# A change to a kernel

A Trainium2 kernel in raw Bass. Each change is traced through the code before it is run; then its result is given, and at the end why.

## The inputs

From the reference program:

~~~python
kernel_name = 'mk_seq_preln_d2_jaxref_r8_c53f82'
~~~

The reference program's inputs, by name, type and shape:

~~~text
L0_attn_x: float32 [2, 1024, 256]
L0_attn_Wq: float32 [256, 256]
L0_attn_Wk: float32 [256, 256]
L0_attn_Wv: float32 [256, 256]
L0_attn_Wo: float32 [256, 256]
L0_ffn_weight: float32 [256, 256]
L0_ffn_gamma: float32 [256]
L0_ffn_beta: float32 [256]
L0_ffn_ln_weight: float32 [256]
L0_ffn_ln_bias: float32 [256]
L1_attn_W_Q: float32 [16, 256, 128]
L1_attn_W_K: float32 [16, 256, 128]
L1_attn_W_V: float32 [16, 256, 128]
L1_attn_W_O: float32 [16, 128, 256]
L1_attn_b_Q: float32 [16, 128]
L1_attn_b_K: float32 [16, 128]
L1_attn_b_V: float32 [16, 128]
L1_attn_b_O: float32 [256]
L1_ffn_gate_weight: float32 [64, 256]
L1_ffn_Wg: float32 [64, 176, 256]
L1_ffn_Wu: float32 [64, 176, 256]
L1_ffn_Wd: float32 [64, 256, 176]
L1_ffn_Sg: float32 [352, 256]
L1_ffn_Su: float32 [352, 256]
L1_ffn_Sd: float32 [256, 352]
~~~

## The kernel

This version passes the check below. Parts that the changes do not touch are left out, as marked.

~~~python
from contextlib import ExitStack
import numpy as np
import concourse.bass as bass
from concourse import mybir
F32 = mybir.dt.float32
F16 = mybir.dt.float16
BF16 = mybir.dt.bfloat16
U32 = mybir.dt.uint32
ALU = mybir.AluOpType
ACT = mybir.ActivationFunctionType
AX = mybir.AxisListType
ds = bass.ds
P = 128
B, S, D = 2, 1024, 256
T = B * S
NT = T // P
BT = S // P
DC = D // P
H = 16
DH0 = D // H
DH1 = 128
EPS = 1e-5
THETA = 10000.0
E, M, C = 64, 176, 96
MH = M // 2
K, NG, TG = 6, 8, 3
GS = E // NG
MS = 352
NMS = MS // MH
NEG = -1e30
ZD = 6
STOP = None
def constants():
    inv = THETA ** (-np.arange(0, DH0, 2, dtype=np.float32) / DH0)
    ang = np.arange(S, dtype=np.float32)[:, None] * inv[None, :].astype(np.float32)
    cos = np.repeat(np.cos(ang), 2, axis=1).astype(np.float32)
    sin = np.repeat(np.sin(ang), 2, axis=1).astype(np.float32)
    sin[:, 0::2] *= -1
    rope = np.stack([cos, sin], 1).reshape(BT, P, 2, DH0).transpose(1, 0, 2, 3)
    ident = np.eye(P, dtype=np.float32)
    mask = np.where(np.arange(P)[:, None] >= np.arange(P)[None, :], 0.0, NEG).astype(np.float32)
    before = (np.arange(P)[:, None] < np.arange(P)[None, :]).astype(np.float32)
# ... lines 43 to 47 left out
def build(nc, t_in, out):
    g = Prog()
    with ExitStack() as ctx:
        def sb(name, shape, dt=F32, c=ctx):
            return c.enter_context(nc.sbuf_tensor(name, shape, dt))
        made = {}
        def sem(name):
            if name not in made:
                made[name] = ctx.enter_context(nc.semaphore(name))
            return made[name]
        g.sb, g.sem, g.t = sb, sem, t_in
        g.bank = [ctx.enter_context(nc.psum_tensor(f"bank{i}", [P, 2, 512], F32)) for i in range(4)]
        g.x = sb("x", [P, NT, D])
        g.xT = sb("xT", [P, DC, T])
        g.identf = sb("identf", [P, P])
        g.identh = sb("identh", [P, P], F16)
        g.identb = sb("identb", [P, P], BF16)
        g.maskb = sb("maskb", [P, P], BF16)
        g.rstd = sb("rstd", [P, NT])
        g.zero = sb("zero", [P, E * C * D // P // ZD])
        g.xrows = nc.dram_tensor("slot_rows", (E * C, D), F32, kind="Internal").ap()
        g.orows = nc.dram_tensor("expert_rows", (E * C, D), F32, kind="Internal").ap()
        g.s_zero, g.s_memset = sem("zeros_landed"), sem("zeros_ready")
        g.mean = sb("mean", [P, NT])
        load(nc, g)
# ... lines 73 to 80 stand in the diff
        with ExitStack() as c1:
            ffn_weights(nc, g, c1)
            norm(nc, g, "n1", "ffn")
            l0_ffn(nc, g)
        if STOP == "ffn0":
            return finish(nc, g, out)
        norm(nc, g, "n2", None)
        with ExitStack() as c2:
            l1_buffers(nc, g, c2)
            for b in range(B):
                attention(nc, g, "a1", b, 1)
                proj_out(nc, g, "o1", 1, b)
        if STOP == "att1":
            return finish(nc, g, out)
        moe(nc, g, out)
def finish(nc, g, out):
    s_out = g.sem("dbg_out")
    with nc.Block() as block:
        @block.sync
        def _(sp):
            sp.dma_start(out.rearrange("b (n p) d -> p (b n) d", p=P), g.x[:, :, :]).then_inc(s_out, 16)
            sp.wait_ge(s_out, 16)
def load(nc, g):
    s_x, s_c, s_v = g.sem("ld_x"), g.sem("ld_const"), g.sem("ld_cast")
    with ExitStack() as c:
        maskf = g.sb("maskf", [P, P], F32, c)
        with nc.Block() as block:
            @block.sync
            def _(sp):
                sp.dma_start(g.identf[:, :], g.t["c_ident"]).then_inc(s_c, 16)
                sp.dma_start(maskf[:, :], g.t["c_mask"]).then_inc(s_c, 16)
                sp.dma_start(g.x[:, :, :], g.t["x"].rearrange("b (n p) d -> p (b n) d", p=P)).then_inc(s_x, 16)
                sp.wait_ge(g.s_memset, 1)
                zv = g.xrows.rearrange("(z p n) d -> z p (n d)", p=P, z=ZD)
                for z in range(ZD):
                    sp.dma_start(zv[z], g.zero[:, :]).then_inc(g.s_zero, 16)
            @block.gpsimd
            def _(pool):
                pool.memset(g.zero[:, :], 0.0).then_inc(g.s_memset, 1)
            @block.vector
            def _(dve):
                dve.wait_ge(s_c, 32)
                dve.tensor_copy(g.identh[:, :], g.identf[:, :]).then_inc(s_v, 1)
                dve.tensor_copy(g.identb[:, :], g.identf[:, :]).then_inc(s_v, 1)
                dve.tensor_copy(g.maskb[:, :], maskf[:, :]).then_inc(s_v, 1)
                dve.wait_ge(s_x, 16)
                dve.wait_ge(s_v, 3)
def norm(nc, g, tag, kind):
    s_st, s_ag, s_sq, s_ch = [g.sem(f"{tag}_{n}") for n in ("stats", "aggr", "sqrt", "chain")]
    s_xn, s_tr = g.sem(f"{tag}_xn"), g.sem(f"{tag}_tr")
    s_ev = [g.sem(f"{tag}_evac{i}") for i in range(2)]
    with ExitStack() as c:
# ... lines 133 to 140 left out
        with nc.Block() as block:
            def evac(eng, p):
                eng.wait_ge(s_tr, p + 1)
                for c_ in range(DC):
                    src = g.bank[p % 2][:, 0, c_ * 256:(c_ + 1) * 256]
                    dst = g.xT[:, c_, p * 256:(p + 1) * 256]
# ... lines 147 to 152 left out
                    elif kind == "ffn":
                        ins = eng.activation(dst, src, ACT.Identity, bias=g.lnb[:, c_:c_ + 1],
                                             scale=g.lnw[:, c_:c_ + 1])
# ... lines 156 to 159 left out
            def _(dve):
# ... lines 161 to 191 left out
                for t in range(NT):
                    dve.tensor_scalar(xn[:, t, :], g.x[:, t, :], g.mean[:, t:t + 1], g.rstd[:, t:t + 1],
                                      ALU.subtract, ALU.mult).then_inc(s_xn, 1)
# ... lines 195 to 197 left out
            def _(act):
                for lv in range(levels):
                    act.wait_ge(s_ch, 3 if lv == 0 else 11)
                    act.activation(sq[:, :], ve, ACT.Sqrt).then_inc(s_sq, 1)
                for p in range(0, NT // 2, 2):
                    evac(act, p)
            @block.tensor
            def _(pe):
                for p in range(NT // 2):
                    pe.wait_ge(s_xn, 2 * p + 2)
                    if p >= 2:
                        pe.wait_ge(s_ev[p % 2], p // 2)
                    for c_ in range(DC):
                        for j in range(2):
                            ins = pe.transpose(g.bank[p % 2][:, 0, (2 * c_ + j) * P:(2 * c_ + j + 1) * P],
# ... lines 213 to 225 stand in the diff
        rope = g.sb("rope", [P, BT, 2, DH0], F32, c)
        rot = [g.sb(f"rot{i}", [P, 2, 2 * D], F32, c) for i in range(2)]
        with nc.Block() as block:
            @block.sync
            def _(sp):
                sp.dma_start(w[:, :, :], g.t["wqkv0"].rearrange("(c p) n -> p c n", p=P)).then_inc(s_w, 16)
                sp.dma_start(rope[:, :, :, :], g.t["c_rope"]).then_inc(s_w, 16)
                sp.dma_start(g.wo0[:, :, :], g.t["wo0"].rearrange("(c p) n -> p c n", p=P)).then_inc(s_wo, 16)
                sp.wait_ge(s_wo, 16)
# ... lines 235 to 240 stand in the diff
                        pe.wait_ge(s_v, t - 1)
                    for half in range(2):
                        cols = slice(0, 512) if half == 0 else slice(512, 768)
                        for c_ in range(DC):
                            ins = pe.matmul(g.bank[2 * half + t % 2][:, 0, 0:cols.stop - cols.start],
                                            g.xT[:, c_, t * P:(t + 1) * P], w[:, c_, cols],
                                            start=(c_ == 0), stop=(c_ == DC - 1))
                    ins.then_inc(s_mm, 1)
# ... lines 249 to 261 stand in the diff
                    ps = g.bank[t % 2][:, 0, :]
                    r = rot[t % 2]
                    if t >= 2:
                        dve.wait_ge(s_lo, t - 1)
                    cs = rope[:, t % BT, 0, :].unsqueeze(1).to_broadcast([P, 2 * H, DH0])
                    dve.tensor_tensor(r[:, 0, :].rearrange("p (h d) -> p h d", d=DH0),
                                      ps.rearrange("p (h d) -> p h d", d=DH0), cs, ALU.mult)
                    for e in range(2):
                        sn = rope[:, t % BT, 1, e::2].unsqueeze(1).to_broadcast([P, 2 * H, DH0 // 2])
                        ins = dve.tensor_tensor(
                            r[:, 1, :].rearrange("p (h i two) -> p h i two", i=DH0 // 2, two=2)[:, :, :, e],
                            ps.rearrange("p (h i two) -> p h i two", i=DH0 // 2, two=2)[:, :, :, 1 - e],
                            sn, ALU.mult)
                    ins.then_inc(s_rot, 1)
                    if t >= 1:
                        low(t - 1)
# ... lines 278 to 283 stand in the diff
                    pool.tensor_tensor(r[:, 0, :], r[:, 0, :], r[:, 1, :], ALU.add).then_inc(s_add, 1)
            @block.scalar
# ... lines 286 to 297 stand in the diff
        if j < BT:
            steps.append(("scores", j))
        if j == BT:
            steps += [("ahead", k) for k in range(ahead)]
        if 1 <= j <= BT:
            steps.append(("turn", j - 1))
        if j >= 2:
            steps.append(("values", j - 2))
    return steps
def attention(nc, g, tag, b, layer):
    dh = DH1 if layer else DH0
    NCH = 6 if layer else 4
    GU = BT + NCH
# ... lines 311 to 314 left out
    s_ready, m_ready, e_ready, r_ready, t_ready, g_ready = \
        [g.sem(f"{tag}_{n}") for n in ("s_ready", "m_ready", "e_ready", "r_ready", "t_ready", "g_ready")]
    g_act, g_dve = g.sem(f"{tag}_g_act"), g.sem(f"{tag}_g_dve")
    t_dve, t_act = g.sem(f"{tag}_t_dve"), g.sem(f"{tag}_t_act")
    w_in = [g.sem(f"{tag}_w{i}") for i in range(2)]
# ... lines 320 to 326 left out
    with ExitStack() as c:
# ... lines 328 to 330 left out
        qT = [g.sb(f"{tag}{b}_q{i}", [rows, S], qdt, c) for i in range(2)]
        kT = [g.sb(f"{tag}{b}_k{i}", [rows, S], qdt, c) for i in range(2)]
        negm = g.sb(f"{tag}{b}_negm", [P, 2, BT], F32, c)
        rsum = g.sb(f"{tag}{b}_rsum", [P, 2, BT], F32, c)
        rinv = g.sb(f"{tag}{b}_rinv", [P, 2, BT], F32, c)
# ... lines 336 to 365 left out
        def prep_evac(eng, k, par, ps, h, is_act):
            cols = slice((k % 2) * 512, (k % 2 + 1) * 512)
            if layer and k >= 4:
                dst = g.vh[par][:, (k - 4) * 4:(k - 3) * 4, :].rearrange("p t d -> p (t d)")
                return eng.activation(dst, ps, ACT.Copy) if is_act else eng.tensor_copy(dst, ps)
            dst = (qT if k < 2 else kT)[par][:, cols]
            if not layer:
                scale = 1.0 if k < 2 else float(DH0) ** -0.5
# ... lines 374 to 377 left out
            scale = float(DH1) ** -0.5 if k < 2 else 1.0
# ... lines 379 to 381 left out
        with nc.Block() as block:
            if layer:
                @block.sync
                def _(sp):
                    def fetch(h, par, refill):
                        if refill:
                            sp.wait_ge(s_ready, (h + (N0 - 2)) * BT + 1)
                        sp.dma_start(g.wh[par][:, :, :], g.t["wqkv1"][ds(h, 1), :, :, :].rearrange(
                            "o p c n -> (o p) c n")).then_inc(w_in[par], 16)
                    fetch(0, 0, False)
                    fetch(1, 1, False)
                    with sp.Fori(1, H // 2) as pair:
                        fetch(pair * 2, 0, True)
                        fetch(pair * 2 + 1, 1, True)
            else:
                @block.gpsimd
                def _(pool):
                    def fetch(h, par, refill):
                        if refill:
                            pool.wait_ge(s_ready, (h + (N0 - 2)) * BT + 1)
                        src = g.qk[:, b * BT:(b + 1) * BT, :, :, :, :].rearrange("p t q h a d -> p t q (h a d)")
                        for a in range(2):
                            dst = g.qh[par][:, :, 0, a * 2 * DH0:(a + 1) * 2 * DH0]
                            pool.tensor_copy(dst, src[:, :, 0, ds(h * (2 * DH0), 2 * DH0)]).then_inc(w_in[par], 1)
                            dst = g.qh[par][:, :, 1, a * 2 * DH0:(a + 1) * 2 * DH0].rearrange(
                                "p t (r d) -> p t r d", r=2)
                            part = src[:, :, 1, ds(h * (2 * DH0) + a * DH0, DH0)]
                            pool.tensor_copy(dst, part.unsqueeze(2).to_broadcast([P, BT, 2, DH0])
                                             ).then_inc(w_in[par], 1)
# ... lines 411 to 416 left out
            def _(pe):
                if b == 0:
                    pe.nop().then_inc(t_ready, TC)
                    pe.nop().then_inc(g_ready, GU)
                pe.wait_ge(w_in[0], N0 // 2 * W1 + W1)
# ... lines 422 to 427 left out
                def head(eng, h, par, more):
                    for kind, j in steps_of(more):
                        if kind == "scores":
# ... lines 431 to 434 left out
                            eng.wait_ge(e_ready, (h + N0) * BT + (BT + j - 1))
                            ps = S_ps[j % 2]
                            for c4 in range(-(-n // 4)):
                                w_ = min(4, n - 4 * c4) * P
                                diag = c4 == i // 4
# ... lines 440 to 446 left out
                        elif kind == "turn":
                            eng.wait_ge(e_ready, (h + N0) * BT + (BT + j + 1))
# ... lines 449 to 466 left out
                        else:
                            u = g_use[kind, j]
                            if j == 0:
                                eng.wait_ge(w_in[1 - par], (h + N0) * (W1 // 2) + (W1 + par * W1 // 2))
# ... lines 471 to 473 left out
            def turned_copy(eng, is_act, h, j):
                for k in range(chunks[j]):
# ... lines 476 to 479 left out
                    if j >= 2:
                        eng.wait_ge(g_ready, (h + N0) * GU + (GU + g_use["values", j - 2] + 1))
                    else:
                        eng.wait_ge(g_ready, (h + N0) * GU + (g_use["values", BT - 2 + j] + 1))
                    w_ = min(4, blocks[j] - 4 * k) * P
                    dst = turned[j % 2][:, k * 512:k * 512 + w_]
                    src = T_ps[ch % 2][:, 0:w_]
                    ins = eng.activation(dst, src, ACT.Copy) if is_act else eng.tensor_copy(dst, src)
                    ins.then_inc(t_act if is_act else t_dve, 1)
            def chunk_out(eng, is_act, h, par, j):
                u = g_use["ahead", j]
                if (u % 2 == 0) == is_act:
                    eng.wait_ge(g_ready, (h + N0) * GU + (GU + u + 1))
                    prep_evac(eng, j, 1 - par, G_ps[u % 2], h + 1, is_act).then_inc(
                        g_act if is_act else g_dve, 1)
            def z_out(eng, is_act, h, par, j, more):
                u = values_use(j, more)
                if (u % 2 == 0) == is_act:
                    eng.wait_ge(g_ready, (h + N0) * GU + (GU + u + 1))
                    eng.wait_ge(r_ready, (h + N0) * BT + (j + 1))
                    t = blocks[j] - 1 + (0 if layer else b * BT)
                    dst = g.z[:, t, ds(h * dh, dh)]
                    src = G_ps[u % 2][:, 0:dh]
# ... lines 503 to 506 left out
                    ins.then_inc(g_act if is_act else g_dve, 1)
            @block.scalar
            def _(act):
                if b == 0:
                    act.nop().then_inc(e_ready, BT)
                    act.nop().then_inc(t_act, TC // 2)
# ... lines 513 to 515 left out
                def head(eng, h, par, more):
                    for kind, j in steps_of(more):
                        if kind == "scores":
                            eng.wait_ge(m_ready, (h + N0) * BT + (j + 1))
                            if j >= 2:
                                eng.wait_ge(t_ready, (h + N0) * TC + (TC + first[j - 1]))
                            else:
                                eng.wait_ge(t_ready, (h + N0) * TC + first[BT - 1 + j])
                            n = blocks[j] * P
                            eng.activation(probs[j % 2][:, 0:n],
                                           S_ps[j % 2].rearrange("p a n -> p (a n)")[:, 0:n], ACT.Exp,
                                           bias=negm[:, par, j:j + 1],
                                           accum_out=rsum[:, par, j:j + 1]).then_inc(e_ready, 1)
# ... lines 529 to 536 left out
            def _(dve):
                if b == 0:
                    dve.nop().then_inc(t_dve, TC // 2)
# ... lines 540 to 542 left out
                def head(eng, h, par, more):
                    for kind, j in steps_of(more):
                        if kind == "scores":
                            eng.wait_ge(s_ready, (h + N0) * BT + (j + 1))
                            n = blocks[j] * P
                            eng.tensor_reduce(negm[:, par, j:j + 1],
                                              S_ps[j % 2].rearrange("p a n -> p (a n)")[:, 0:n],
                                              AX.X, ALU.max, negate=True).then_inc(m_ready, 1)
                        elif kind == "turn":
                            turned_copy(eng, False, h, j)
                        elif kind == "values":
                            eng.wait_ge(e_ready, (h + N0) * BT + (BT + j + 1))
                            eng.reciprocal(rinv[:, par, j:j + 1], rsum[:, par, j:j + 1]).then_inc(r_ready, 1)
                            z_out(eng, False, h, par, j, more)
                        else:
                            chunk_out(eng, False, h, par, j)
                all_heads(dve, head)
def proj_out(nc, g, tag, layer, b=0):
    NC = H if layer else DC
    GR = -(-NC // 4)
    tiles = list(range(BT)) if layer else list(range(NT))
    w = g.wo1 if layer else g.wo0
# ... lines 565 to 571 stand in the diff
            def _(pe):
                def out(n):
                    pe.wait_ge(s_c, (N0 + n + 1) * GR)
                    if n >= 2:
                        pe.wait_ge(s_add, N0 + n - 1)
                    for k in range(NC):
                        ins = pe.matmul(g.bank[2 + n % 2][:, 0, 0:D], zT[n % 2][:, k, :], w[:, k, :],
# ... lines 579 to 584 stand in the diff
                            pe.wait_ge(s_c, N0 * GR + m - 1)
                        nk = min(4, NC - 4 * r)
                        for k in range(nk):
                            ins = pe.transpose(g.bank[m % 2][:, 0, k * P:(k + 1) * P],
                                               g.z[:, t, (4 * r + k) * P:(4 * r + k + 1) * P], g.identf[:, :])
                        ins.then_inc(s_t, 1)
                    if n:
                        out(n - 1)
                out(len(tiles) - 1)
            @block.vector
            def _(dve):
                def add(n):
                    t = b * BT + tiles[n] if layer else tiles[n]
# ... lines 598 to 602 left out
                for n, t in enumerate(tiles):
                    for r in range(GR):
# ... lines 605 to 609 left out
                        dst = zT[n % 2][:, 4 * r:4 * r + nk, :]
                        src = g.bank[m % 2][:, 0, 0:nk * P].rearrange("p (k q) -> p k q", k=nk)
                        if layer:
                            bv = g.bv[:, 4 * r:4 * r + nk].unsqueeze(2).to_broadcast([P, nk, P])
                            dve.tensor_tensor(dst, src, bv, ALU.add).then_inc(s_c, 1)
                        else:
                            dve.tensor_copy(dst, src).then_inc(s_c, 1)
# ... lines 617 to 622 stand in the diff
                    for n, t in enumerate(tiles):
                        pool.tensor_tensor(g.x[:, b * BT + t, :], g.x[:, b * BT + t, :], g.bo[:, :],
                                           ALU.add).then_inc(s_bo, 1)
def ffn_weights(nc, g, c1):
    g.wf = g.sb("wf", [P, DC, D], F32, c1)
    g.lnw = g.sb("lnw", [P, DC], F32, c1)
    g.lnb = g.sb("lnb", [P, DC], F32, c1)
    g.beta = g.sb("beta", [P, D], F32, c1)
    s_in, s_ch, s_ab, s_all = [g.sem(f"fw_{n}") for n in ("in", "chain", "absmax", "all")]
    s_sg = g.sem("fw_sign")
    with ExitStack() as c:
        w = g.sb("fw_w", [P, DC, D], F32, c)
        gam = g.sb("fw_gamma", [P, D], F32, c)
        am = g.sb("fw_am", [P, 2], F32, c)
        with nc.Block() as block:
            @block.sync
            def _(sp):
                sp.dma_start(w[:, :, :], g.t["ffn_w"].rearrange("(c p) n -> p c n", p=P)).then_inc(s_in, 16)
                sp.dma_start(gam[:, :], g.t["gamma"].partition_broadcast(P)).then_inc(s_in, 16)
                sp.dma_start(g.beta[:, :], g.t["beta"].partition_broadcast(P)).then_inc(s_in, 16)
                sp.dma_start(g.lnw[:, :], g.t["ln_w"]).then_inc(s_in, 16)
                sp.dma_start(g.lnb[:, :], g.t["ln_b"]).then_inc(s_in, 16)
            @block.vector
            def _(dve):
                dve.wait_ge(s_in, 80)
                dve.tensor_reduce(am[:, 0:1], w[:, :, :], AX.XY, ALU.max,
                                  apply_absolute_value=True).then_inc(s_ab, 1)
                dve.wait_ge(s_all, 1)
                dve.tensor_scalar(gam[:, :], gam[:, :], am[:, 1:2], None, ALU.mult).then_inc(s_ch, 1)
                dve.wait_ge(s_ch, 1)
                dve.wait_ge(s_sg, 1)
                dve.tensor_tensor(g.wf[:, :, :], g.wf[:, :, :],
                                  gam[:, :].unsqueeze(1).to_broadcast([P, DC, D]), ALU.mult).then_inc(s_ch, 1)
                dve.wait_ge(s_ch, 2)
            @block.gpsimd
            def _(pool):
                pool.wait_ge(s_ab, 1)
                pool.partition_all_reduce(am[:, 1:2], am[:, 0:1], P, bass.bass_isa.ReduceOp.max).then_inc(s_all, 1)
            @block.scalar
            def _(act):
                act.wait_ge(s_in, 80)
                act.activation(g.wf[:, :, :], w[:, :, :], ACT.Sign).then_inc(s_sg, 1)
def l0_ffn(nc, g):
    s_mm, s_bt, s_add = [g.sem(f"f0_{n}") for n in ("mm", "beta", "add")]
    with nc.Block() as block:
        @block.tensor
        def _(pe):
            for t in range(NT):
                if t >= 4:
                    pe.wait_ge(s_add, t - 3)
                for c_ in range(DC):
                    ins = pe.matmul(g.bank[t % 4][:, 0, 0:D], g.xT[:, c_, t * P:(t + 1) * P], g.wf[:, c_, :],
                                    start=(c_ == 0), stop=(c_ == DC - 1))
                ins.then_inc(s_mm, 1)
        @block.gpsimd
        def _(pool):
            for t in range(NT):
                pool.tensor_tensor(g.x[:, t, :], g.x[:, t, :], g.beta[:, :], ALU.add).then_inc(s_bt, 1)
        @block.vector
        def _(dve):
            for t in range(NT):
                dve.wait_ge(s_mm, t + 1)
                dve.wait_ge(s_bt, t + 1)
                dve.tensor_tensor(g.x[:, t, :], g.bank[t % 4][:, 0, 0:D], g.x[:, t, :], ALU.add).then_inc(s_add, 1)
def l1_buffers(nc, g, c2):
    g.wh = [g.sb(f"wh{i}", [P, DC, 3 * P], F32, c2) for i in range(2)]
    g.vh = [g.sb(f"vh{i}", [P, BT, P], F32, c2) for i in range(2)]
# ... lines 690 to 693 left out
    s_in, s_b = g.sem("l1_in"), g.sem("l1_bias")
    with nc.Block() as block:
        @block.sync
        def _(sp):
            for dst, name in ((g.bq, "b_Q"), (g.bk, "b_K"), (g.bv, "b_V")):
                sp.dma_start(dst[:, :], g.t[name]).then_inc(s_in, 16)
            sp.dma_start(g.bo[:, :], g.t["b_O"].partition_broadcast(P)).then_inc(s_in, 16)
            sp.dma_start(g.wo1[:, :, :], g.t["wo1"]).then_inc(s_in, 16)
            sp.wait_ge(s_in, 80)
        @block.vector
        def _(dve):
            dve.wait_ge(s_in, 80)
            dve.tensor_scalar(g.bq[:, :], g.bq[:, :], float(DH1) ** -0.5, None, ALU.mult).then_inc(s_b, 1)
            dve.wait_ge(s_b, 1)
# ... lines 708 to 725 left out
def router(nc, g, c):
# ... lines 727 to 729 left out
    before = g.sb("before", [P, P], F32, c)
# ... lines 731 to 752 left out
    s_in, s_ch, s_lg, s_ex, s_m, s_pos, s_w = [g.sem(f"r_{n}") for n in
                                              ("in", "chain", "logits", "exp", "mask", "pos", "weights")]
    s_gu, s_sil, s_h, s_dn, s_add, s_idx, s_sc, s_cst = [g.sem(f"r_{n}") for n in
                                                       ("gu", "silu", "h", "down", "add", "idx", "scatter", "const")]
    g.s_wgu = [g.sem(f"x_wgu{i}") for i in range(XB)]
    logits = g.bank[0].rearrange("p a n -> p (a n)").rearrange("p (t e) -> p t e", e=E)
    pos = g.bank[1].rearrange("p a n -> p (a n)").rearrange("p (t e) -> p t e", e=E)
    count = g.bank[0][:, 0, 0:E]
    NQ = T // 512
    with nc.Block() as block:
        @block.sync
        def _(sp):
            for dst, name in ((gate, "gate"), ):
                sp.dma_start(dst[:, :, :], g.t[name].rearrange("(c p) n -> p c n", p=P)).then_inc(s_in, 16)
            sp.dma_start(before[:, :], g.t["c_before"]).then_inc(s_in, 16)
            sp.dma_start(iota[:, :], g.t["c_iota"]).then_inc(s_in, 16)
            sp.dma_start(sgu[:, :, :], g.t["sgu"]).then_inc(s_w, 16)
            sp.dma_start(sd[:, :, :], g.t["sd"]).then_inc(s_w, 16)
            for e in range(XB):
                sp.dma_start(g.wgu[e][:, :, :], g.t["wgu"][e]).then_inc(g.s_wgu[e], 16)
                sp.dma_start(g.wd[e][:, :, :], g.t["wd"][e]).then_inc(g.s_wgu[e], 16)
        gu_steps = [(q, m) for q in range(NQ) for m in range(NMS)]
        @block.tensor
        def _(pe):
# ... lines 777 to 802 left out
            pe.matmul(count, onesb[:, :], cm[:, NT, :], start=True, stop=True).then_inc(s_pos, 1)
# ... lines 804 to 813 left out
        def _(act):
            act.wait_ge(s_ex, 1)
            act.activation(sc[:, :, :], tmp[:, :, :], ACT.Exp).then_inc(s_ex, 1)
            for n in range(len(gu_steps)):
                act.wait_ge(s_gu, n + 1)
                if n >= 2:
                    act.wait_ge(s_h, n - 1)
                act.activation(sg[n % 2][:, :], g.bank[2][0:MH, n % 2, :], ACT.Silu).then_inc(s_sil, 1)
        @block.vector
        def _(dve):
# ... lines 824 to 830 left out
            def shared(upto):
                nonlocal done
                while done < upto:
                    q, m = gu_steps[done]
                    dve.wait_ge(s_sil, done + 1)
                    dve.tensor_tensor(hT[:, m, q * 512:(q + 1) * 512], g.bank[3][0:MH, done % 2, :],
                                      sg[done % 2][:, :], ALU.mult).then_inc(s_h, 1)
# ... lines 838 to 913 left out
        def _(pool):
            pool.wait_ge(g.s_zero, 16 * ZD)
            pool.wait_ge(s_idx, 1)
            for t in range(NT):
                for k in range(K):
                    pool.indirect_dma_start(out=g.xrows, out_offset=bass.IndirectOffsetOnAxis(
                        ap=g.widx[:, k, t:t + 1], axis=0), in_=g.xn[:, t, :], in_offset=None,
                        bounds_check=E * C - 1, oob_is_err=False).then_inc(s_sc, 16)
            pool.wait_ge(s_sc, 16 * NT * K)
# ... lines 923 to 1050 left out
        def _(pool):
            for t in range(NT):
                if t >= NB:
                    pool.wait_ge(s_acc, K * (t - NB + 1))
                for k in range(K):
                    pool.indirect_dma_start(out=rows[t % NB][:, k, :], out_offset=None, in_=g.orows,
                                            in_offset=bass.IndirectOffsetOnAxis(ap=g.ridx[:, k, t:t + 1], axis=0),
                                            bounds_check=E * C - 1, oob_is_err=False).then_inc(s_g[t % NB], 16)
        @block.vector
        def _(dve):
            for t in range(NT):
                dve.wait_ge(s_g[t % NB], 16 * K * (t // NB + 1))
                for k in range(K):
                    if k:
                        dve.wait_ge(s_acc, K * t + k)
                    dve.scalar_tensor_tensor(g.x[:, t, :], rows[t % NB][:, k, :], g.wk[:, t, k:k + 1],
                                             g.x[:, t, :], ALU.mult, ALU.add).then_inc(s_acc, 1)
        @block.sync
        def _(sp):
            for t in range(NT):
                sp.wait_ge(s_acc, K * (t + 1))
                sp.dma_start(ov[:, t, :], g.x[:, t, :]).then_inc(s_st, 16)
            sp.wait_ge(s_st, 16 * NT)
# ... lines 1074 to 1111 left out
~~~

## The check

Each version is built for the chip and then run in the instruction-level simulator with its race detector on. The run must end, and the outputs must be finite and agree with the reference within bounds. A version can fail by a data race, a semaphore race, a deadlock, NaN or inf, wrong values, a read of memory that it has not written, or a refusal by the build. The simulator fills memory that was never written with NaN and refuses most reads of bytes that still belong to an earlier tile. The race detector takes semaphore waits and drains, with what follows from them, as order. Queue order serves between TensorE's matmuls and transposes, except in the row-tile case below; on another engine it does not order a compute instruction's write after an earlier compute instruction's read, whatever the distance. It also counts as data races, when nothing orders them, two engines on one PSUM bank and 32-partition quadrant, reads included; two matmuls from different row tiles of one tiling mode into one bank and quadrant; and two Pool instructions in which different Q7 cores both read or both write the same 16 partitions, the cores being counted from each operand's start partition. A wait on an engine's compute instruction covers its earlier compute instructions. Most reads of SBUF or PSUM bytes last written under another tensor's name are refused, padding included.

## Change 1, to the kernel above

~~~diff
--- before.py
+++ after.py
@@ -73,8 +73,7 @@
         norm(nc, g, "n0", None)
         with ExitStack() as c0:
             l0_qkv(nc, g, c0)
-            for b in range(B):
-                attention(nc, g, "a0", b, 0)
+            l0_attention(nc, g)
             proj_out(nc, g, "o0", 0)
         if STOP == "att0":
             return finish(nc, g, out)
@@ -213,13 +212,12 @@
                                                xn[:, 2 * p + j, c_ * P:(c_ + 1) * P], g.identf[:, :])
                     ins.then_inc(s_tr, 1)
 def l0_qkv(nc, g, c0):
-    g.qk = g.sb("qk_parts", [P, NT, 2, H, 2, DH0], F16, c0)
-    g.v0 = g.sb("v0", [P, NT, D], F32, c0)
-    g.z = g.sb("z0", [P, NT, D], F32, c0)
+    g.qk = g.sb("qk_parts", [P, B * H + 2, BT, 2, 2 * DH0], F16, c0)
+    g.v0 = g.sb("v0", [P, B * H, BT, DH0], F32, c0)
+    g.zl = g.sb("z_by_head", [P, B * H + 1, BT * DH0], F32, c0)
     g.wo0 = g.sb("wo0", [P, DC, D], F32, c0)
-    g.qh = [g.sb(f"qh{i}", [P, BT, 2, 4 * DH0], F16, c0) for i in range(2)]
     s_w, s_mm = g.sem("q0_w"), g.sem("q0_mm")
-    s_wo = g.sem("q0_wo")
+    s_wo, s_sw = g.sem("q0_wo"), g.sem("q0_scaled")
     s_rot, s_v, s_add, s_hi, s_lo = [g.sem(f"q0_{n}") for n in ("rot", "v", "add", "hi", "lo")]
     with ExitStack() as c:
         w = g.sb("wqkv0", [P, DC, 3 * D], F32, c)
@@ -235,6 +233,7 @@
             @block.tensor
             def _(pe):
                 pe.wait_ge(s_w, 32)
+                pe.wait_ge(s_sw, 1)
                 for t in range(NT):
                     if t >= 2:
                         pe.wait_ge(s_rot, t - 1)
@@ -249,13 +248,16 @@
             @block.vector
             def _(dve):
                 dve.wait_ge(s_w, 32)
+                dve.tensor_scalar(w[:, :, D:2 * D], w[:, :, D:2 * D], float(DH0) ** -0.5, None,
+                                  ALU.mult).then_inc(s_sw, 1)
                 def low(t):
                     dve.wait_ge(s_add, t + 1)
                     dve.wait_ge(s_hi, t + 1)
                     r = rot[t % 2][:, 0, :].rearrange("p (q h d) -> p q h d", q=2, h=H)
+                    hs = slice(t // BT * H, (t // BT + 1) * H)
                     for q in range(2):
-                        ins = dve.tensor_tensor(g.qk[:, t, q, :, 1, :], r[:, q], g.qk[:, t, q, :, 0, :],
-                                                ALU.subtract)
+                        part = g.qk[:, hs, t % BT, q, :]
+                        ins = dve.tensor_tensor(part[:, :, DH0:2 * DH0], r[:, q], part[:, :, 0:DH0], ALU.subtract)
                     ins.then_inc(s_lo, 1)
                 for t in range(NT):
                     dve.wait_ge(s_mm, t + 1)
@@ -278,6 +280,7 @@
                 low(NT - 1)
             @block.gpsimd
             def _(pool):
+                pool.memset(g.qk[:, B * H:B * H + 2, :, :, :], 0.0)
                 for t in range(NT):
                     pool.wait_ge(s_rot, t + 1)
                     r = rot[t % 2]
@@ -286,12 +289,263 @@
             def _(act):
                 for t in range(NT):
                     act.wait_ge(s_mm, t + 1)
-                    act.activation(g.v0[:, t, :], g.bank[2 + t % 2][:, 0, 0:D], ACT.Copy).then_inc(s_v, 1)
+                    hs = slice(t // BT * H, (t // BT + 1) * H)
+                    act.activation(g.v0[:, hs, t % BT, :], g.bank[2 + t % 2][:, 0, 0:D].rearrange(
+                        "p (h d) -> p h d", d=DH0), ACT.Copy).then_inc(s_v, 1)
                     act.wait_ge(s_add, t + 1)
                     r = rot[t % 2][:, 0, :].rearrange("p (q h d) -> p q h d", q=2, h=H)
                     for q in range(2):
-                        ins = act.activation(g.qk[:, t, q, :, 0, :], r[:, q], ACT.Copy)
+                        ins = act.activation(g.qk[:, hs, t % BT, q, 0:DH0], r[:, q], ACT.Copy)
                     ins.then_inc(s_hi, 1)
+def l0_attention(nc, g):
+    NH = B * H
+    R = 96
+    CH = 4
+    QW = S // CH
+    VW = 32
+    PRO_MISC, PRO_DVE, PRO_ACT = 10, 4, 6
+    names = ("st_ready", "e_ready", "s1_ready", "m_ready", "misc_ready", "misc_dve", "misc_act",
+             "pv_ready", "zt_out", "inv", "preset")
+    st_ready, e_ready, s1_ready, m_ready, misc_ready, misc_dve, misc_act, pv_ready, zt_out, s_inv, s_pre = \
+        [g.sem(f"a0_{n}") for n in names]
+    w_in = [g.sem(f"a0_w{i}") for i in range(2)]
+    v_in = g.sem("a0_v_in")
+    P0, ZT, MA, MB = 0, 4, 5, 6
+    with ExitStack() as c:
+        qT = [g.sb(f"a0_q{i}", [R, S], F16, c) for i in range(4)]
+        kT = [g.sb(f"a0_k{i}", [R, S], F16, c) for i in range(4)]
+        qh = [g.sb(f"a0_qh{i}", [P, BT, 2, R], F16, c) for i in range(2)]
+        vh = [g.sb(f"a0_vh{i}", [P, BT, VW], F32, c) for i in range(4)]
+        pT = [g.sb(f"a0_p{i}", [P, S], F32, c) for i in range(2)]
+        negm = [g.sb(f"a0_negm{i}", [P, BT], F16, c) for i in range(2)]
+        zts = [g.sb(f"a0_zt{i}", [P, QW], F32, c) for i in range(2)]
+        rinv = g.sb("a0_rinv", [P, 2, CH], F32, c)
+        ST = [g.bank[i].rearrange("p a n -> p (a n)") for i in range(2)]
+        S1 = g.bank[2]
+        zT = g.bank[3][:, 0, 0:QW]
+        misc = g.bank[3][:, 1, :]
+        def s1_place(t):
+            i = BT - 1 - t
+            return S1.rearrange("p a n -> p (a n)")[:, 0:(i + 1) * P] if i >= 4 else S1[:, t % 2, 0:(i + 1) * P]
+        s1_steps = [[0], [1], [2], [3], [4, 5], [6, 7], [], []]
+        def bodies(eng, body):
+            with eng.Fori(0, NH // 4) as i:
+                for s in range(4):
+                    body(i * 4 + s, s)
+        with nc.Block() as block:
+            @block.gpsimd
+            def _(pool):
+                for i in range(2):
+                    pool.memset(qh[i][:, :, :, 4 * DH0:R], 0.0).then_inc(s_pre, 1)
+                pool.wait_ge(s_pre, 2)
+                for i in range(2):
+                    pool.memset(qh[i][:, :, 1, 4 * DH0:4 * DH0 + 1], 1.0).then_inc(s_pre, 1)
+                for i in range(4):
+                    pool.memset(vh[i][:, :, DH0 + 1:VW], 0.0).then_inc(s_pre, 1)
+                    pool.memset(vh[i][:, :, DH0:DH0 + 1], 1.0).then_inc(s_pre, 1)
+                pool.memset(zts[1][:, :], 1.0).then_inc(zt_out, 1)
+                pool.wait_ge(s_pre, 12)
+                def fetch(m, s, v):
+                    for a in range(2):
+                        src = g.qk[:, ds(m, 1), :, 0, :].rearrange("p o t d -> p (o t) d")
+                        pool.tensor_copy(qh[s % 2][:, :, 0, a * 2 * DH0:(a + 1) * 2 * DH0], src
+                                         ).then_inc(w_in[s % 2], 1)
+                        src = g.qk[:, ds(m, 1), :, 1, a * DH0:(a + 1) * DH0].rearrange("p o t d -> p (o t) d")
+                        dst = qh[s % 2][:, :, 1, a * 2 * DH0:(a + 1) * 2 * DH0].rearrange("p t (r d) -> p t r d", r=2)
+                        pool.tensor_copy(dst, src.unsqueeze(2).to_broadcast([P, BT, 2, DH0])).then_inc(w_in[s % 2], 1)
+                    if v:
+                        src = g.v0[:, ds(m, 1), :, :].rearrange("p o t d -> p (o t) d")
+                        pool.tensor_copy(vh[s][:, :, 0:DH0], src).then_inc(v_in, 1)
+                for m in range(4):
+                    if m >= 2:
+                        pool.wait_ge(misc_ready, 4 * (m - 1))
+                    fetch(m, m, True)
+                with pool.Fori(1, NH // 4) as i:
+                    for s in range(4):
+                        pool.wait_ge(st_ready, (i * 4 + s) * BT - (3 * BT - 1))
+                        fetch(i * 4 + s, s, True)
+                for m in range(NH, NH + 2):
+                    pool.wait_ge(st_ready, (m - 3) * BT + 1)
+                    fetch(m, m % 4, False)
+            def turn_chunk(pe, k, s):
+                for j in range(4):
+                    ins = pe.matmul(misc[0:R, j * P:(j + 1) * P], qh[s % 2][:, (k % 2) * 4 + j, k // 2, :],
+                                    g.identh[:, :], start=True, stop=True)
+                ins.then_inc(misc_ready, 1)
+            def max_scores(pe, t, s):
+                i = BT - 1 - t
+                ps = s1_place(t)
+                for c4 in range(-(-(i + 1) // 4)):
+                    w_ = min(4, i + 1 - 4 * c4) * P
+                    diag = c4 == i // 4
+                    pe.matmul(ps[:, c4 * 512:c4 * 512 + w_], qT[s][:, i * P:(i + 1) * P],
+                              kT[s][:, c4 * 512:c4 * 512 + w_], start=True, stop=not diag)
+                    if diag:
+                        ins = pe.matmul(ps[:, i * P:(i + 1) * P], g.identb[:, :], g.maskb[:, :],
+                                        start=False, stop=True)
+                ins.then_inc(s1_ready, 1)
+            def max_rows(pe, half, s):
+                for j in range(4):
+                    i = (1 - half) * 4 + j
+                    t = BT - 1 - i
+                    ins = pe.matmul(misc[64:65, j * P:(j + 1) * P], negm[s % 2][:, t:t + 1], g.identh[:, :],
+                                    start=True, stop=True)
+                ins.then_inc(misc_ready, 1)
+            @block.tensor
+            def _(pe):
+                pe.nop().then_inc(pv_ready, BT)
+                for m in range(2):
+                    for k in range(4):
+                        if k == 0:
+                            pe.wait_ge(w_in[m], 4)
+                        if k in (1, 2):
+                            pe.wait_ge(misc_dve, 2 * m + k)
+                        elif k == 3 or m:
+                            pe.wait_ge(misc_act, 2 * m + (1 if k == 3 else 0))
+                        turn_chunk(pe, k, m)
+                pe.wait_ge(misc_act, 4)
+                pe.wait_ge(misc_dve, 4)
+                for t in range(BT):
+                    if t:
+                        pe.wait_ge(m_ready, t if t < 5 else t - 1)
+                    max_scores(pe, t, 0)
+                for half in range(2):
+                    pe.wait_ge(m_ready, 4 + 4 * half)
+                    if half:
+                        pe.wait_ge(misc_act, 5)
+                    max_rows(pe, half, 0)
+                def body(n, s):
+                    def values(k):
+                        pe.wait_ge(e_ready, n * BT + (BT + k + 1))
+                        if k == 0:
+                            pe.wait_ge(v_in, n + 1)
+                            pe.wait_ge(zt_out, n + 1)
+                        for q in range(k // 2, CH):
+                            lo = max(k * P, q * QW)
+                            hi = (q + 1) * QW
+                            ins = pe.matmul(zT[VW * q:VW * (q + 1), lo - q * QW:hi - q * QW], vh[s][:, k, :],
+                                            pT[k % 2][:, lo - k * P:hi - k * P], start=(k == 0),
+                                            stop=(k == min(2 * q + 1, BT - 1)), skip_group_check=True)
+                        ins.then_inc(pv_ready, 1)
+                    for k in range(BT):
+                        if k == 0:
+                            pe.wait_ge(misc_act, n * 4 + PRO_ACT)
+                        pe.wait_ge(e_ready, n * BT + (BT + k - 1))
+                        width = (BT - k) * P
+                        for c4 in range(-(-width // 512)):
+                            w_ = min(512, width - c4 * 512)
+                            ins = pe.matmul(ST[k % 2][:, c4 * 512:c4 * 512 + w_], kT[s][:, k * P:(k + 1) * P],
+                                            qT[s][:, k * P + c4 * 512:k * P + c4 * 512 + w_],
+                                            start=True, stop=c4 > 0)
+                            if c4 == 0:
+                                ins = pe.matmul(ST[k % 2][:, 0:P], g.maskb[:, :], g.identb[:, :],
+                                                start=False, stop=True)
+                        ins.then_inc(st_ready, 1)
+                        for t in s1_steps[k]:
+                            if t == 0:
+                                pe.wait_ge(misc_dve, n * 3 + (PRO_DVE - 1))
+                                pe.wait_ge(m_ready, n * BT + BT)
+                            else:
+                                pe.wait_ge(m_ready, n * BT + (BT + (t if t < 5 else t - 1)))
+                            max_scores(pe, t, (s + 1) % 4)
+                        if k < 4:
+                            if k == 0:
+                                pe.wait_ge(w_in[s % 2], n * 2 + (8 - 2 * (s % 2)))
+                            elif k < 3:
+                                pe.wait_ge(misc_dve, n * 3 + (PRO_DVE + k))
+                            else:
+                                pe.wait_ge(misc_act, n * 4 + (PRO_ACT + 1))
+                            turn_chunk(pe, k, s)
+                        if k == 4:
+                            pe.wait_ge(misc_act, n * 4 + (PRO_ACT + 2))
+                            pe.wait_ge(zt_out, n + 1)
+                            for half in range(2):
+                                ins = pe.transpose(misc[:, half * P:(half + 1) * P],
+                                                   zts[(s + 1) % 2][:, half * P:(half + 1) * P], g.identf[:, :])
+                            ins.then_inc(misc_ready, 1)
+                        if k == 5:
+                            pe.wait_ge(misc_dve, n * 3 + (PRO_DVE + 3))
+                            pe.wait_ge(m_ready, n * BT + (BT + 4))
+                            max_rows(pe, 0, s + 1)
+                        if k >= 1:
+                            values(k - 1)
+                        if k == 7:
+                            pe.wait_ge(misc_act, n * 4 + (PRO_ACT + 3))
+                            pe.wait_ge(m_ready, n * BT + (BT + 8))
+                            max_rows(pe, 1, s + 1)
+                    values(BT - 1)
+                bodies(pe, body)
+                pe.wait_ge(zt_out, NH + 1)
+                pe.wait_ge(misc_act, PRO_ACT + 4 * NH)
+                for half in range(2):
+                    ins = pe.transpose(misc[:, half * P:(half + 1) * P],
+                                       zts[1][:, half * P:(half + 1) * P], g.identf[:, :])
+                ins.then_inc(misc_ready, 1)
+            def chunk_out(eng, k, s, is_act):
+                dst = (qT if k < 2 else kT)[s][:, (k % 2) * 512:(k % 2 + 1) * 512]
+                if is_act:
+                    return eng.activation(dst, misc[0:R, :], ACT.Copy)
+                return eng.tensor_copy(dst, misc[0:R, :])
+            def rows_out(act, half, s):
+                cols = slice(512, 1024) if half == 0 else slice(0, 512)
+                return act.activation(qT[s][64:65, cols], misc[64:65, :], ACT.Copy)
+            @block.scalar
+            def _(act):
+                act.nop().then_inc(e_ready, BT)
+                for m in range(2):
+                    for k in (2, 3):
+                        act.wait_ge(misc_ready, 4 * m + k + 1)
+                        chunk_out(act, k, m, True).then_inc(misc_act, 1)
+                for half in range(2):
+                    act.wait_ge(misc_ready, 9 + half)
+                    rows_out(act, half, 0).then_inc(misc_act, 1)
+                def body(n, s):
+                    for k in range(BT):
+                        act.wait_ge(st_ready, n * BT + (k + 1))
+                        act.wait_ge(pv_ready, n * BT + (BT + k - 1))
+                        width = (BT - k) * P
+                        act.activation(pT[k % 2][:, 0:width], ST[k % 2][:, 0:width], ACT.Exp).then_inc(e_ready, 1)
+                        if k in (2, 3):
+                            act.wait_ge(misc_ready, n * 7 + (PRO_MISC + P0 + k + 1))
+                            chunk_out(act, k, (s + 2) % 4, True).then_inc(misc_act, 1)
+                        if k in (5, 7):
+                            act.wait_ge(misc_ready, n * 7 + (PRO_MISC + (MA if k == 5 else MB) + 1))
+                            rows_out(act, 0 if k == 5 else 1, (s + 1) % 4).then_inc(misc_act, 1)
+                bodies(act, body)
+            @block.vector
+            def _(dve):
+                def maximum(t, s, count):
+                    dve.wait_ge(s1_ready, count)
+                    dve.tensor_reduce(negm[s % 2][:, t:t + 1], s1_place(t), AX.X, ALU.max,
+                                      negate=True).then_inc(m_ready, 1)
+                def z_out(n, count):
+                    dve.wait_ge(misc_ready, count)
+                    zv = misc[:, 0:2 * P].rearrange("p (a q v) -> p a q v", a=2, v=VW)
+                    dve.reciprocal(rinv[:, :, :], zv[:, :, :, DH0]).then_inc(s_inv, 1)
+                    dve.wait_ge(s_inv, n + 1)
+                    dst = g.zl[:, ds(n, 1), :].rearrange("p o (q a d) -> p (o a) q d", q=CH, a=2)
+                    dve.tensor_tensor(dst, zv[:, :, :, 0:DH0],
+                                      rinv[:, :, :].unsqueeze(3).to_broadcast([P, 2, CH, DH0]),
+                                      ALU.mult).then_inc(misc_dve, 1)
+                for m in range(2):
+                    for k in range(2):
+                        dve.wait_ge(misc_ready, 4 * m + k + 1)
+                        chunk_out(dve, k, m, False).then_inc(misc_dve, 1)
+                for t in range(BT):
+                    maximum(t, 0, t + 1)
+                def body(n, s):
+                    for k in range(BT):
+                        for t in s1_steps[k]:
+                            maximum(t, s + 1, n * BT + (BT + t + 1))
+                        if k < 2:
+                            dve.wait_ge(misc_ready, n * 7 + (PRO_MISC + P0 + k + 1))
+                            chunk_out(dve, k, (s + 2) % 4, False).then_inc(misc_dve, 1)
+                        if k == 4:
+                            z_out(n, n * 7 + (PRO_MISC + ZT + 1))
+                    dve.wait_ge(pv_ready, n * BT + 2 * BT)
+                    dve.tensor_copy(zts[s % 2][:, :], zT).then_inc(zt_out, 1)
+                bodies(dve, body)
+                z_out(NH, PRO_MISC + 7 * NH + 1)
 def head_steps(ahead):
     steps = []
     for j in range(BT + 2):
@@ -565,7 +819,10 @@
     s_t, s_c, s_mm, s_add, s_w = [g.sem(f"{tag}_{n}") for n in ("turn", "copy", "mm", "add", "w")]
     s_bo = g.sem(f"{tag}_bo")
     N0 = b * BT
+    s_z = g.sem(f"{tag}_z")
     with ExitStack() as c:
+        if not layer:
+            g.z = g.sb("z0", [P, NT, D], F32, c)
         zT = [g.sb(f"{tag}{b}_zT{i}", [P, NC, P], F32, c) for i in range(2)]
         with nc.Block() as block:
             @block.tensor
@@ -579,6 +836,8 @@
                                         start=(k == 0), stop=(k == NC - 1))
                     ins.then_inc(s_mm, 1)
                 for n, t in enumerate(tiles):
+                    if not layer:
+                        pe.wait_ge(s_z, n + 1)
                     for r in range(GR):
                         m = n * GR + r
                         if m >= 2:
@@ -617,6 +876,14 @@
                     if n:
                         add(n - 1)
                 add(len(tiles) - 1)
+            if not layer:
+                @block.scalar
+                def _(act):
+                    for t in tiles:
+                        b0 = t // BT
+                        src = g.zl[:, 1 + b0 * H:1 + (b0 + 1) * H, (t % BT) * DH0:(t % BT + 1) * DH0]
+                        act.activation(g.z[:, t, :].rearrange("p (h d) -> p h d", d=DH0), src,
+                                       ACT.Copy).then_inc(s_z, 1)
             if layer:
                 @block.gpsimd
                 def _(pool):
~~~

### Trace

1. Hunks in order.
 - Build: `l0_attention(nc, g)` replaces two `attention(..., 0)` calls.
 - `l0_qkv`: `g.qk` becomes [P,34,8,2,32] F16, `g.v0` [P,32,8,16], `g.zl` [P,33,128]; `g.qh` goes; `s_sw` is new.
 - PE waits `s_sw`. DVE scales the K columns of `w`. The `low` and ACT writes are re-indexed by head, and Pool zeroes slots 32 and 33.
 - `l0_attention`: new buffers, 14 semaphores, ST in `bank[0..1]`, S1 in `bank[2]`, zT and misc in the two halves of `bank[3]`.
 - `proj_out`: local `g.z`, `s_z`, a PE wait, and an ACT regroup.

2. K scaling. DVE waits `s_w` 32, scales `w[:, :, D:2 * D]` in place and increments `s_sw`; PE waits for it. Rope is linear, so 16^-0.5 reaches the K parts once. The new path has no second scale, since `chunk_out` is a plain copy.

3. Head-major writes. For t=9, `hs`=16:32 and token block 1; ACT writes `[.., 0:DH0]` and increments `s_hi`. DVE waits `s_hi` and writes the other 16. Is anything in `g.qk` unwritten when fetched? Heads 0..31 are filled by t=0..15, and 32 and 33 by `pool.memset(g.qk[:, B * H:B * H + 2...`. That memset has no increment, but later Pool instructions carry `s_add`, DVE waits on the last one, and a wait covers earlier Pool work. Filled.

4. Product layout. Fetch gives q rows [hi,lo,hi,lo] and k rows [hi,hi,lo,lo], so all four products appear. Row 64 is 1 in kT and 0 in qT until `rows_out`; rows 65..95 are 0. The two overlapping `qh` memsets are separated by `pool.wait_ge(s_pre, 2)`; the total is 2+2+8=12, which matches.

5. Fetch reuse. Does head n overwrite `qh` or `vh` too early? The wait is 8n-23 = 8(n-3)+1, the first scores of body n-3. `qh[n%2]` held head n-2, turned in body n-4; `vh[s]` held head n-4, last read by `values(7)` of body n-4. PE had issued both before that increment. PE waits `w_in` at 2n+8 (even) or 2n+6 (odd): n=0 needs fetches 0 and 2, giving 8; n=1 gives 8; n=31 gives 68, parity 1 fetches 1..33, 17×4=68. All counts meet.

6. Misc counts. The prologue does 8 chunks and 2 rows, so 10; a body does 4+1+2=7. DVE: 4, then 3 a body. ACT: 6, then 4 a body. Bank reuse in body n:
 - k=0 follows ACT 4n+6, the last rows.
 - k=1 needs DVE 3n+5, chunk 0; k=2 needs 3n+6.
 - k=3 needs ACT 4n+7; k=4 needs 4n+8.
 - k=5 needs DVE 3n+7, which is `z_out`; k=7 needs ACT 4n+9.
 
 The prologue m=1 waits 2, 3, 4 and 3 in the same pattern. Each reader is finished before PE writes that bank, so no conflict appears.

7. The wait `n * 3 + (PRO_DVE - 1)` looks short: n=0 gives 3 where head 1 needs 4. The prologue line `pe.wait_ge(misc_dve, 4)` supplies it. For n=1 it is 6 = 4+2, both q chunks of body 0. ACT's kT chunks are under 4n+6. Enough.

8. S1 bank. Tiles t=0..3 may span both halves; each waits for all previous reductions. t=4 waits +4 and uses half 0; t=5 waits +4 and uses half 1; t=6 waits +5 (t=4 read); t=7 waits +6. The next t=0 waits for all eight. PE and DVE never share a bank.

9. ST and pT. Scores k wait e_ready 8n+8+k-1, meaning exp k-2 is done. Exp k waits pv_ready 8n+8+k-1, meaning values k-2 is done; at k=0 that is previous values 6, at k=1 values 7. `values(k-1)` waits 8n+8+k, which is exp k-1. First trip: 7 and 8 are covered by the nops of 8.

10. Row 64. `rows_out` half 0 writes columns 512:1024, and t=4..7 maxima read columns 0:512. Its misc_ready comes after t=0..3 on PE. Half 1 waits m_ready +8. The DVE zero written there precedes it through misc_dve and misc_ready. `max_rows` maps i=4+j to t=3-j, and half 1 i=j to t=7-j, matching the copied columns. Rounding max to F16 only shifts the exponent; numerator and the ones column share it, so it cancels.

11. Masks. `maskb.T @ I` puts mask[q,k] at [key, query]; the row form uses `I.T @ maskb`. Both follow the opening matmul with `start=False` on the same columns.

12. zT. q starts on partitions 0, 32, 64, 96, M=32. `start=(k == 0)` hits all four quadrants, and the Trainium skill (PSUM page) says first_mm clears per bank and written quadrant, so the groups do not erase each other. k=1, q=0 writes columns 128:256 from pT 0:128; the last is k=7, q=3, columns 128:256. Stops land at k=2q+1. Body n waits zt_out n+1, which is the copy of body n-1, so DVE has read before overwrite. zt_out's lone Pool increment cannot be replaced by one of DVE's copies: DVE's first copy needs values that wait on 1.

13. Output. Body 0 transposes the memset `zts[1]`, giving finite 1s into `zl[0]`. Body n writes head n-1 into slot n; the epilogue reads `zts[1]`, waits 33 = 1+32, and fills slot 32. misc column is a,q,v and the token block is 2q+a, equal to `(q a d)`. `rinv` rewrite: z_out's misc_dve is waited by PE at k=5 and DVE waits later misc_ready, so the old read is ordered. `(o a)` merges a size-1 axis of odd stride; the Trainium skill does not say how the builder treats it. The multiply has only one PSUM input, as the Vector limit in the Trainium skill (PSUM page) requires.

14. Deadlock walk. At k=5, PE t=6 needs max 4; DVE does max 4, max 5, z_out (its transpose issued at k=4), then 6 and 7. ACT at k=5 waits for MA, which PE issues before values(4), whose exp is already done. At k=7 PE values(6) needs exp 6, after rows 0; MB follows, then exp 7 and rows 1. Values(7) last. DVE's end copy waits for 8n+16. No circle.

15. Operands. negm F16 with identh F16, M=1 at output partition 64, a legal column start. `tensor_reduce` into F16 is a max, not a sum, so accumulation precision is not at stake. Heads 32 and 33 are zero, finite. Space grows by about 10 KiB on a total near 150 KiB.

16. `proj_out`. ACT writes z tile t from slots 1+16·b0 onward, increments `s_z`; PE waits n+1 before transposing. `g.z` is fully written before use. Whether omitted lines already define a scalar part is unseen.

17. Weighing: no printed count or index fails. Remaining risks are builder rules, namely F16 max output and the size-1 merge. The riskiest new access is zT's reuse across heads, closed by `pe.wait_ge(zt_out, n + 1)`. The forecast is a pass.

Verdict before the run: it passes the check (chance of passing: 80 in 100).

### Result

The version passed the check.

## Why change 1 passed

A near version failed with a data race:

~~~text
PsumBankConflict: PSUM bank conflict (core 0): Activation READ(bank0) and the earlier PE WRITE(bank0) both use PSUM bank 1, partitions 0-31, and nothing orders them: the earlier instruction is PE instruction #159 and engine Activation is only synchronized with PE instructions through #158.
Prior Instruction I-948 :  PE Matmult out=[dt.float32@bank0_set+512:[[1024, 128], [1, 512]]] in=[dt.float16@a0_q0_set+512:[[1024, 96], [1, 512]], dt.float16@a0_k0_set:[[1024, 96], [1, 128]]] start_tensor_calc=True stop_tensor_calc=True tile_size=(128, 128) tile_position=(0, 0) 
[cut]
~~~

From that version to this one:

~~~diff
--- before.py
+++ after.py
@@ -30,5 +30,5 @@
 NEG = -1e30
 ZD = 6
-STOP = "att0"
+STOP = None
 def constants():
     inv = THETA ** (-np.arange(0, DH0, 2, dtype=np.float32) / DH0)
@@ -435,6 +435,7 @@
                         for c4 in range(-(-width // 512)):
                             w_ = min(512, width - c4 * 512)
-                            pe.matmul(ST[k % 2][:, c4 * 512:c4 * 512 + w_], kT[s][:, k * P:(k + 1) * P],
-                                      qT[s][:, k * P + c4 * 512:k * P + c4 * 512 + w_], start=True, stop=c4 > 0)
+                            ins = pe.matmul(ST[k % 2][:, c4 * 512:c4 * 512 + w_], kT[s][:, k * P:(k + 1) * P],
+                                            qT[s][:, k * P + c4 * 512:k * P + c4 * 512 + w_],
+                                            start=True, stop=c4 > 0)
                             if c4 == 0:
                                 ins = pe.matmul(ST[k % 2][:, 0:P], g.maskb[:, :], g.identb[:, :],
@@ -450,5 +451,5 @@
                         if k < 4:
                             if k == 0:
-                                pe.wait_ge(w_in[s % 2], (n // 2 if isinstance(n, int) else n) * 2 + (8 - 2 * (s % 2)))
+                                pe.wait_ge(w_in[s % 2], n * 2 + (8 - 2 * (s % 2)))
                             elif k < 3:
                                 pe.wait_ge(misc_dve, n * 3 + (PRO_DVE + k))
@@ -483,5 +484,4 @@
             def chunk_out(eng, k, s, is_act):
                 dst = (qT if k < 2 else kT)[s][:, (k % 2) * 512:(k % 2 + 1) * 512]
-                scale = 1.0 if k < 2 else float(DH0) ** -0.5
                 if is_act:
                     return eng.activation(dst, misc[0:R, :], ACT.Copy)
~~~

The easiest place to break is the increment that hands a score tile from PE to ACT. At k=0 the width is 1024, so PE issues three matmuls: columns 0:512, the mask onto 0:128, then columns 512:1024 in the second PSUM bank. ACT waits `act.wait_ge(st_ready, n * BT + (k + 1))` and reads all of `ST[k % 2][:, 0:width]`. In this version `ins = pe.matmul(ST[k % 2][:, c4 * 512:c4 * 512 + w_], ...)` rebinds `ins` on the second piece, so `ins.then_inc(st_ready, 1)` sits on the last matmul.

The near version dropped that assignment, leaving `ins` on the mask matmul. Its message fits: the PE write at `bank0_set+512`, with moving operand `a0_q0_set+512`, is #159, while Activation is synchronized only through #158. The same gap would exist for k=0..3 (widths 1024, 896, 768, 640); for k>=4 one piece precedes the mask matmul, which then is last. Those other trips are not run to a message.

The deciding rule is in the check's text and the PSUM page: a wait on an engine's compute instruction covers that instruction and the engine's earlier compute instructions, not a later one, and two engines on one bank and quadrant must be ordered.

On a chip. No chip run of this version is shown, and a pass in the simulator leaves that open.

The trace in hindsight. The forecast was right, but the deciding point was never tested. Step 9 says "Scores k" and counts the `e_ready` and `pv_ready` waits, but it never names `st_ready` or asks which of the three matmuls carries its increment.

Step 14 is false in "MB follows, then exp 7": exp 7 waits only for `st_ready` 8n+8 and `pv_ready` 8n+14, that is values 5, and does not need MB. The absence of a cycle stands.

Recounted and correct: `w_in` 8, 8 and 68; misc 10 then 7 a body; the S1 and `zt_out` waits.

Step 15's space growth rests on left-out lines. The result settles the doubts about the `(o a)` merge, the F16 maximum output and the space, as far as the build goes, and whether the omitted lines of `proj_out` clash with the new scalar part.

To carry over. When a PE loop issues several matmuls into one multi-bank tile with an extra mask matmul in between, check for each width that the variable carrying the increment is bound to the last matmul issued, not only that the wait counts match.
